# GAT layer: four-slot one-hot ring, re-cut pass loop, and early release of the convolution weights and rows

A Trainium2 kernel in raw Bass, reviewed for correctness before it was run.

## The reference

~~~python
import numpy as np
import jax
import jax.numpy as jnp
def _softmax(x, axis=-1):
    return jax.nn.softmax(x, axis=axis)
def _gelu(x):
    return jax.nn.gelu(x, approximate=True)
def _silu(x):
    return jax.nn.silu(x)
def _sigmoid(x):
    return jax.nn.sigmoid(x)
def _layernorm(x, axis=-1, eps=1e-05):
    m = jnp.mean(x, axis=axis, keepdims=True)
    v = jnp.var(x, axis=axis, keepdims=True)
    return (x - m) / jnp.sqrt(v + eps)
def _scatter_add(tgt, idx, src, axis=0):
    return tgt.at[idx].add(src)
def _segment_sum(src, seg, n):
    return jax.ops.segment_sum(src, seg, n)
kernel_name = 'mk_gnn_preln_d2_gnn_r8_703ef8'
def setup_inputs(seed: int=0):
    np.random.seed(seed)
    _w = jnp.asarray
    def _rec_inputs():
        import jax
        import jax.numpy as jnp
        _gk = jax.random.key(seed)
        x = -0.000124 + 1 * jax.random.normal(jax.random.fold_in(_gk, 1), (6250, 256), jnp.float32)
        _s = jax.random.randint(jax.random.fold_in(_gk, 2), (50000,), 0, 6250, jnp.int32)
        _d = jax.random.randint(jax.random.fold_in(_gk, 3), (50000,), 0, 6250, jnp.int32)
        _loop = jnp.arange(6250, dtype=jnp.int32)
        src = jnp.concatenate([_s, _d, _loop])
        dst = jnp.concatenate([_d, _s, _loop])
        _o = jnp.argsort(dst, stable=True)
        src = src[_o]
        dst = dst[_o]
        edge_weight = jax.random.uniform(jax.random.fold_in(_gk, 12), (106250,), jnp.float32, 0.0, 0.999999)
        return (x, src, dst, edge_weight)
    x, src, dst, edge_weight = _rec_inputs()
    def _L0_gnn_setup():
        import jax, jax.numpy as jnp
        import numpy as np
        N_NODES = 18870
        N_EDGES = 150000
        DIM = 256
        EPS = 1e-05
        def _layer_norm(x, g, b):
            mu = jnp.mean(x, axis=-1, keepdims=True)
            var = jnp.mean(jnp.square(x - mu), axis=-1, keepdims=True)
            return (x - mu) * jax.lax.rsqrt(var + EPS) * g + b
        def _gcn_conv(x, edge_index, edge_weight, W, b):
            n = x.shape[0]
            row, col = (edge_index[0], edge_index[1])
            loop = jnp.arange(n, dtype=row.dtype)
            row = jnp.concatenate([row, loop])
            col = jnp.concatenate([col, loop])
            ew = jnp.concatenate([edge_weight, jnp.ones((n,), dtype=x.dtype)])
            deg = jax.ops.segment_sum(ew, col, num_segments=n)
            dis = jnp.where(deg > 0, jax.lax.rsqrt(jnp.where(deg > 0, deg, 1.0)), 0.0)
            norm = dis[row] * ew * dis[col]
            h = x @ W.T
            msg = h[row] * norm[:, None]
            out = jax.ops.segment_sum(msg, col, num_segments=n)
            return out + b
        def _block(x, edge_index, edge_weight, g, bln, W, b):
            h = _layer_norm(x, g, bln)
            h = _gcn_conv(h, edge_index, edge_weight, W, b)
            h = jax.nn.relu(h)
            return x + h
        key = jax.random.key(seed)
        ks = jax.random.split(key, 8)
        s = 0.05
        return {'x': jax.random.normal(ks[0], (N_NODES, DIM), dtype=jnp.float32), 'edge_index': jax.random.randint(ks[1], (2, N_EDGES), 0, N_NODES, dtype=jnp.int64) if jax.config.jax_enable_x64 else jax.random.randint(ks[1], (2, N_EDGES), 0, N_NODES).astype(jnp.int32), 'edge_weight': jax.random.uniform(ks[2], (N_EDGES,), dtype=jnp.float32), 'ln6_g': jnp.ones((DIM,), jnp.float32), 'ln6_b': jnp.zeros((DIM,), jnp.float32), 'W6': jax.random.normal(ks[3], (DIM, DIM), jnp.float32) * s, 'b6': jnp.zeros((DIM,), jnp.float32), 'ln7_g': jnp.ones((DIM,), jnp.float32), 'ln7_b': jnp.zeros((DIM,), jnp.float32), 'W7': jax.random.normal(ks[4], (DIM, DIM), jnp.float32) * s, 'b7': jnp.zeros((DIM,), jnp.float32), 'Wp': jax.random.normal(ks[5], (DIM, DIM), jnp.float32) * s, 'bp': jnp.zeros((DIM,), jnp.float32)}
    _L0_gnn_all = _L0_gnn_setup()
    _L0_gnn_in = {k: v for k, v in _L0_gnn_all.items() if k in ('ln6_g', 'ln6_b', 'W6', 'b6', 'ln7_g', 'ln7_b', 'W7', 'b7', 'Wp', 'bp')}
    del _L0_gnn_all
    def _L1_gnn_setup():
        import jax, jax.numpy as jnp
        import numpy as np
        N = 1250
        E = 40000
        IN = 256
        H = 4
        C1 = 64
        C2 = 256
        def _segment_softmax(logits, seg, n):
            m = jax.lax.stop_gradient(jax.ops.segment_max(logits, seg, num_segments=n))
            e = jnp.exp(logits - m[seg])
            s = jax.ops.segment_sum(e, seg, num_segments=n)
            return e / (s[seg] + 1e-16)
        def _prelu(x, a):
            return jnp.where(x > 0, x, a * x)
        key = jax.random.key(seed)
        ks = jax.random.split(key, 12)
        g = lambda k, shp: jax.random.normal(k, shp, jnp.float32) * 0.05
        return {'x': jax.random.normal(ks[0], (N, IN), jnp.float32), 'edge_index': jax.random.randint(ks[1], (2, E), 0, N), 'gat_W': g(ks[2], (IN, H * C1)), 'att_src': g(ks[3], (H, C1)), 'att_dst': g(ks[4], (H, C1)), 'gat_bias': jnp.zeros((H * C1,), jnp.float32), 'prelu1_a': jnp.full((H * C1,), 0.25, jnp.float32), 'Wq': g(ks[5], (H * C1, C2)), 'bq': jnp.zeros((C2,), jnp.float32), 'Wk': g(ks[6], (H * C1, C2)), 'bk': jnp.zeros((C2,), jnp.float32), 'Wv': g(ks[7], (H * C1, C2)), 'bv': jnp.zeros((C2,), jnp.float32), 'Wskip': g(ks[8], (H * C1, C2)), 'bskip': jnp.zeros((C2,), jnp.float32), 'prelu2_a': jnp.full((C2,), 0.25, jnp.float32)}
    _L1_gnn_all = _L1_gnn_setup()
    _L1_gnn_in = {k: v for k, v in _L1_gnn_all.items() if k in ('gat_W', 'att_src', 'att_dst', 'gat_bias', 'prelu1_a', 'Wq', 'bq', 'Wk', 'bk', 'Wv', 'bv', 'Wskip', 'bskip', 'prelu2_a')}
    del _L1_gnn_all
    return {'x': x, 'src': src, 'dst': dst, 'edge_weight': edge_weight, 'L0_gnn_ln6_g': _L0_gnn_in['ln6_g'], 'L0_gnn_ln6_b': _L0_gnn_in['ln6_b'], 'L0_gnn_W6': _L0_gnn_in['W6'], 'L0_gnn_b6': _L0_gnn_in['b6'], 'L0_gnn_ln7_g': _L0_gnn_in['ln7_g'], 'L0_gnn_ln7_b': _L0_gnn_in['ln7_b'], 'L0_gnn_W7': _L0_gnn_in['W7'], 'L0_gnn_b7': _L0_gnn_in['b7'], 'L0_gnn_Wp': _L0_gnn_in['Wp'], 'L0_gnn_bp': _L0_gnn_in['bp'], 'L1_gnn_gat_W': _L1_gnn_in['gat_W'], 'L1_gnn_att_src': _L1_gnn_in['att_src'], 'L1_gnn_att_dst': _L1_gnn_in['att_dst'], 'L1_gnn_gat_bias': _L1_gnn_in['gat_bias'], 'L1_gnn_prelu1_a': _L1_gnn_in['prelu1_a'], 'L1_gnn_Wq': _L1_gnn_in['Wq'], 'L1_gnn_bq': _L1_gnn_in['bq'], 'L1_gnn_Wk': _L1_gnn_in['Wk'], 'L1_gnn_bk': _L1_gnn_in['bk'], 'L1_gnn_Wv': _L1_gnn_in['Wv'], 'L1_gnn_bv': _L1_gnn_in['bv'], 'L1_gnn_Wskip': _L1_gnn_in['Wskip'], 'L1_gnn_bskip': _L1_gnn_in['bskip'], 'L1_gnn_prelu2_a': _L1_gnn_in['prelu2_a']}
def reference(x, src, dst, edge_weight, L0_gnn_ln6_g, L0_gnn_ln6_b, L0_gnn_W6, L0_gnn_b6, L0_gnn_ln7_g, L0_gnn_ln7_b, L0_gnn_W7, L0_gnn_b7, L0_gnn_Wp, L0_gnn_bp, L1_gnn_gat_W, L1_gnn_att_src, L1_gnn_att_dst, L1_gnn_gat_bias, L1_gnn_prelu1_a, L1_gnn_Wq, L1_gnn_bq, L1_gnn_Wk, L1_gnn_bk, L1_gnn_Wv, L1_gnn_bv, L1_gnn_Wskip, L1_gnn_bskip, L1_gnn_prelu2_a):
    import jax
    import jax.numpy as jnp
    def _L0_gnn_ref(x, edge_index, edge_weight, ln6_g, ln6_b, W6, b6, ln7_g, ln7_b, W7, b7, Wp, bp):
        import jax, jax.numpy as jnp
        import numpy as np
        N_NODES = 18870
        N_EDGES = 150000
        DIM = 256
        EPS = 1e-05
        def _layer_norm(x, g, b):
            mu = jnp.mean(x, axis=-1, keepdims=True)
            var = jnp.mean(jnp.square(x - mu), axis=-1, keepdims=True)
            return (x - mu) * jax.lax.rsqrt(var + EPS) * g + b
        def _gcn_conv(x, edge_index, edge_weight, W, b):
            n = x.shape[0]
            row, col = (edge_index[0], edge_index[1])
            loop = jnp.arange(n, dtype=row.dtype)
            row = jnp.concatenate([row, loop])
            col = jnp.concatenate([col, loop])
            ew = jnp.concatenate([edge_weight, jnp.ones((n,), dtype=x.dtype)])
            deg = jax.ops.segment_sum(ew, col, num_segments=n)
            dis = jnp.where(deg > 0, jax.lax.rsqrt(jnp.where(deg > 0, deg, 1.0)), 0.0)
            norm = dis[row] * ew * dis[col]
            h = x @ W.T
            msg = h[row] * norm[:, None]
            out = jax.ops.segment_sum(msg, col, num_segments=n)
            return out + b
        def _block(x, edge_index, edge_weight, g, bln, W, b):
            h = _layer_norm(x, g, bln)
            h = _gcn_conv(h, edge_index, edge_weight, W, b)
            h = jax.nn.relu(h)
            return x + h
        x = _block(x, edge_index, edge_weight, ln6_g, ln6_b, W6, b6)
        x = _block(x, edge_index, edge_weight, ln7_g, ln7_b, W7, b7)
        return x @ Wp.T + bp
    def _L1_gnn_ref(x, edge_index, gat_W, att_src, att_dst, gat_bias, prelu1_a, Wq, bq, Wk, bk, Wv, bv, Wskip, bskip, prelu2_a):
        import jax, jax.numpy as jnp
        import numpy as np
        N = 1250
        E = 40000
        IN = 256
        H = 4
        C1 = 64
        C2 = 256
        def _segment_softmax(logits, seg, n):
            m = jax.lax.stop_gradient(jax.ops.segment_max(logits, seg, num_segments=n))
            e = jnp.exp(logits - m[seg])
            s = jax.ops.segment_sum(e, seg, num_segments=n)
            return e / (s[seg] + 1e-16)
        def _prelu(x, a):
            return jnp.where(x > 0, x, a * x)
        n = x.shape[0]
        loops = jnp.arange(n)
        src = jnp.concatenate([edge_index[0], loops])
        dst = jnp.concatenate([edge_index[1], loops])
        h = (x @ gat_W).reshape(n, H, C1)
        a_src = jnp.einsum('nhc,hc->nh', h, att_src)
        a_dst = jnp.einsum('nhc,hc->nh', h, att_dst)
        logits = jax.nn.leaky_relu(a_src[src] + a_dst[dst], negative_slope=0.2)
        alpha = _segment_softmax(logits, dst, n)
        msg = h[src] * alpha[:, :, None]
        x1 = jax.ops.segment_sum(msg, dst, num_segments=n).reshape(n, H * C1) + gat_bias
        x1 = _prelu(x1, prelu1_a)
        q = x1 @ Wq + bq
        k = x1 @ Wk + bk
        v = x1 @ Wv + bv
        s2, d2 = (edge_index[0], edge_index[1])
        scale = 1.0 / jnp.sqrt(jnp.float32(C2))
        logits2 = jnp.einsum('ec,ec->e', q[d2], k[s2]) * scale
        alpha2 = _segment_softmax(logits2, d2, n)
        out = jax.ops.segment_sum(v[s2] * alpha2[:, None], d2, num_segments=n)
        out = out + x1 @ Wskip + bskip
        return _prelu(out, prelu2_a)
    edge_index = jnp.stack([src, dst])
    h = jnp.maximum(_layernorm(x, axis=-1), 0.0)
    x = x + _L0_gnn_ref(h, edge_index, edge_weight, L0_gnn_ln6_g, L0_gnn_ln6_b, L0_gnn_W6, L0_gnn_b6, L0_gnn_ln7_g, L0_gnn_ln7_b, L0_gnn_W7, L0_gnn_b7, L0_gnn_Wp, L0_gnn_bp)
    h = jnp.maximum(_layernorm(x, axis=-1), 0.0)
    x = x + _L1_gnn_ref(h, edge_index, L1_gnn_gat_W, L1_gnn_att_src, L1_gnn_att_dst, L1_gnn_gat_bias, L1_gnn_prelu1_a, L1_gnn_Wq, L1_gnn_bq, L1_gnn_Wk, L1_gnn_bk, L1_gnn_Wv, L1_gnn_bv, L1_gnn_Wskip, L1_gnn_bskip, L1_gnn_prelu2_a)
    return x
_drawn_inputs = setup_inputs
def setup_inputs(seed=0):
    import zlib
    import numpy as np
    out = dict(_drawn_inputs(seed))
    spreads = {'L0_gnn_ln6_g': (1.0, 0.6),
     'L0_gnn_ln6_b': (0.0, 0.1),
     'L0_gnn_b6': (0.0, 0.1),
     'L0_gnn_ln7_g': (1.0, 0.6),
     'L0_gnn_ln7_b': (0.0, 0.1),
     'L0_gnn_b7': (0.0, 0.1),
     'L0_gnn_bp': (0.0, 0.1),
     'L1_gnn_gat_bias': (0.0, 0.1),
     'L1_gnn_prelu1_a': (0.25, 0.6),
     'L1_gnn_bq': (0.0, 2.0),
     'L1_gnn_bk': (0.0, 2.0),
     'L1_gnn_bv': (0.0, 0.1),
     'L1_gnn_bskip': (0.0, 0.1),
     'L1_gnn_prelu2_a': (0.25, 0.6)}
    factors = {'L1_gnn_att_src': 8.0, 'L1_gnn_att_dst': 29.269, 'L1_gnn_Wq': 21.854, 'L1_gnn_Wk': 8.0}
    for name, (base, spread) in spreads.items():
        noise = np.random.default_rng([zlib.crc32(name.encode()), seed]).standard_normal(out[name].shape)
        drawn = base * np.exp(spread * noise) if base else spread * noise
        out[name] = jnp.asarray(drawn.astype(out[name].dtype))
    for name, factor in factors.items():
        out[name] = (out[name] * factor).astype(out[name].dtype)
    return out
~~~

## The kernel before

This version passed the check below.

Parts that the change does not touch are left out, as marked.

~~~python
from contextlib import ExitStack
import concourse.bass as bass
from concourse import mybir
F32 = mybir.dt.float32
I32 = mybir.dt.int32
I16 = mybir.dt.int16
ALU = mybir.AluOpType
ACT = mybir.ActivationFunctionType
P = 128
N = 6250
E = 106250
D = 256
H = 4
HC = D // H
U = 8
GE = U * P
NG = -(-E // GE)
NC = NG * U
NT = -(-N // P)
NP = NT * P
NW = NP + P
ROW = 260
RW = D + 1
AGW = 264
UW = 16
GW = UW * P
NGW = NC // UW
NBW = 4
QW = 4
NLOOP = 8
LN_EPS = 1e-5
BIG = 1.0e30
IOA = bass.IndirectOffsetOnAxis
TW = 6
NCH = -(-NC // P)
TABLE_BITS = (1 << 14) - 1
TABLE_FITS = "the table is worked out from the group's own destinations"
WINDOW_FITS = "a group's windows end less than P nodes after the next group's first node"
class Shared:
    pass
class Tally:
    def __init__(self, eng, sem):
        self.eng, self.sem, self.base, self.k = eng, sem, 0, 0
    def at(self, base):
        self.base, self.k = base, 0
    def chain(self, ins):
        self.k += 1
        ins.then_inc(self.sem, 1)
        self.eng.wait_ge(self.sem, self.base + self.k)
        return ins
def load_pack(nc, m, eng, g):
    both = eng.value_load(m.ctw[0:1, bass.ds(g * TW + TW - 1, 1)]) & TABLE_BITS
    bounded = lambda v, lo, hi: nc.s_assert_within(v, lo, hi, skip_runtime_bounds_check_because=TABLE_FITS)
    return bounded(both & 63, 1, NT), bounded(both >> 6, 0, NT)
def semaphores(nc, c, tag):
# ... lines 56 to 59 left out
    def sem(name):
        sems.append(nc.alloc_semaphore(tag + name))
        return sems[-1]
    c.callback(release)
    return sem
def hold(m, eng):
    eng.sem_inc(m.held[str(eng.engine)], 1)
def window_start(nc, d0, i):
    return nc.s_assert_within(d0 + i * P, 0, NP - 1, skip_runtime_bounds_check_because=WINDOW_FITS)
def load_wide(nc, m, eng, g, keys):
    lim = {"d0": (0, 0, N - 1), "nwin": (1, 1, NT), "base": (2, 0, NGW + NT), "last": (3, 0, N - 1), "xb": (4, 0, NT)}
    return [nc.s_assert_within(eng.value_load(m.ctw[0:1, bass.ds(g * TW + k, 1)]) & TABLE_BITS, lo, hi,
                               skip_runtime_bounds_check_because=TABLE_FITS)
            for k, lo, hi in (lim[n] for n in keys)]
def first_layer(nc, m, a):
    TB = 4
    NTB = NGW // TB
    A = 8
    B = P // A
    LB = 7
    NLB = NT // LB
    GC = 8
    NGC = -(-NGW // GC)
    CW = D + 2
    LD, ST, KN = 32, 32, 10
    NH = NBW * UW
    assert NTB * TB == NGW and NLB * LB == NT
    with ExitStack() as c:
        tag = "g1_"
        sb = lambda n, s, d=F32: c.enter_context(nc.sbuf_tensor(tag + n, s, d))
        sem = semaphores(nc, c, tag)
        psb = lambda n: c.enter_context(nc.psum_tensor(tag + n, [P, 512], F32))
        G = sb("G", [P, NBW, UW, CW])
        with ExitStack() as ids_only:
            dstR = ids_only.enter_context(nc.sbuf_tensor(tag + "dstR", [P, NC], I32))
# ... lines 95 to 116 left out
        with ExitStack() as rows_only:
            h = rows_only.enter_context(nc.sbuf_tensor(tag + "h", [P, NT, RW], F32))
# ... lines 119 to 123 left out
        psW = c.enter_context(nc.psum_tensor(tag + "psW", [P, 2, 512], F32))
# ... lines 125 to 142 left out
        WLOADS = ((m.w6, "W6T"), (m.w7, "W7T"), (m.wp, "WpT"), (m.wv, "Wv"), (m.wsk, "Wskip"))
        NWL = len(WLOADS) + len(m.ROWS) + 1
# ... lines 145 to 172 left out
                    pool.indirect_dma_start(G[:, b, u, 0:width], None, m.t1,
                                            IOA(ap=m.srcI[:, g * UW + u:g * UW + u + 1], axis=0)).then_inc(s_g[b][u // QW], 16)
        @block.sync
        def _(sp):
            for j in range(1, NLB, 2):
                sp.dma_start(h[:, batch(j), 0:D], rows(a["x"])[:, batch(j), :]).then_inc(s_x[j], 16)
            sp.dma_start(m.srcI[:], a["src_cols"]).then_inc(s_si, 16)
            with nc.allow_non_contiguous_dma(reason="first destination of each group"):
                sp.dma_start(d0w[0:1, 0:NGW], a["ends"][0:1, :, 0]).then_inc(s_ld, 16)
            sp.dma_start(m.wF[:, 0:NC], a["w_cols"]).then_inc(s_ld, 16)
            sp.dma_start(dstR[:], a["dst_cols"]).then_inc(s_ld, 16)
            sp.wait_ge(s_set, 2)
            sp.dma_start(m.t1[NP:NW, :], zrow[:, 0, 0:RW]).then_inc(s_z1, 16)
            for j in range(NLB):
                sp.wait_ge(s_nrm2, j + 1)
                sp.dma_start(rows(m.t1)[:, batch(j), :], h[:, batch(j), :]).then_inc(s_t1[j], 16)
            sp.wait_ge(s_sr16, 1)
            sp.dma_start(m.srow.rearrange("(q e) -> q e", e=P), sr16[:]).then_inc(s_srow, 16)
            for k, n in enumerate(m.ROWS):
                sp.dma_start(m.rows[:, k, :], a[n].partition_broadcast(P)).then_inc(s_w, 16)
            for t_, n in WLOADS:
                sp.dma_start(t_[:], a[n].rearrange("(k p) n -> p k n", p=P)).then_inc(s_w, 16)
            sp.dma_start(m.bsk[:], a["bskip"].rearrange("(a n) -> a n", a=1)).then_inc(s_w, 16)
            def sources(b):
                sp.dma_start(srow[:, b % 2, :], m.srow[b * UW * P:(b + 1) * UW * P].partition_broadcast(P)).then_inc(s_sl[b], 16)
            sp.wait_ge(s_srow, 16)
            sources(0)
            sources(1)
            sp.wait_ge(s_set, 2)
            for t_, n in ((m.t3, AGW), (m.xa, D), (m.sk, D), (m.t2, D), (m.x1, RW), (m.t4, RW), (m.qk, RW)):
                sp.dma_start(t_[NP - P:NW, :].rearrange("(k p) n -> p k n", p=P), zrow[:, :, 0:n]).then_inc(s_z, 16)
            sp.dma_start(m.h0[NP:NW, :], zrow[:, 0, 0:D]).then_inc(s_z, 16)
            sp.wait_ge(s_z, 16 * 8)
            sp.wait_ge(s_sums, 2)
            with nc.allow_non_contiguous_dma(reason="the blocks of a group's own rows and columns"):
                for gi in range(TB):
                    sp.dma_start(m.wsum.rearrange("(t g a b) -> g a t b", g=TB, a=A, b=B)[gi],
                                 sums[gi * A:gi * A + A, :, gi, :]).then_inc(s_wst, 16)
# ... lines 211 to 217 left out
            places = m.relrow.rearrange("(c w e) -> w c e", w=P, e=P)
            sp.dma_start(places[:, 0:NC // P, :], rr[:, 0:NC // P, :]).then_inc(s_z, 16)
            sp.dma_start(places[0:NC % P, NC // P, :], rr[0:NC % P, NC // P, :]).then_inc(s_z, 16)
            sp.wait_ge(s_dis, 1)
            with nc.allow_non_contiguous_dma(reason="a column of the table"):
                sp.dma_start(rows(m.t1)[:, :, D], dis[:]).then_inc(s_col, 16)
            for b in range(2, NBW):
                sp.wait_ge(s_lh, b - 1)
                sources(b)
            sp.wait_ge(s_col, 16)
            sp.wait_ge(s_w, 16 * NWL)
            def load(n, start):
                sp.dma_start(own[:], m.t1[bass.ds(start, P), :]).then_inc(s_own, 16)
# ... lines 231 to 260 left out
        def _(dve):
# ... lines 262 to 315 left out
            for t in range(NTB):
# ... lines 317 to 323 left out
                dve.wait_ge(s_v, y.base + y.k)
                nc.vector.tensor_tensor(four(hi[:, t % 2], A), four(hi[:, t % 2], A), each(m.wF[:, 0:NC], A), ALU.mult).then_inc(s_hi, 1)
            y.chain(nc.vector.memset(zero[:], 0.0))
            y.chain(nc.vector.tensor_tensor(spw[0:1, 0:NGW], d0w[0:1, 1:NGW + 1], d0w[0:1, 0:NGW], ALU.subtract))
# ... lines 328 to 387 left out
            for k in range(NGC):
# ... lines 389 to 398 left out
                if k == 0:
                    dve.wait_ge(s_pt, 1)
                nc.vector.tensor_tensor(hi3, hi3, each(psT[:, 0:NGW], NT), ALU.mult).then_inc(s_hi2, 1)
            dve.wait_ge(s_mm2, NGC)
            y.chain(nc.vector.tensor_scalar(deg[:], psO[:, 0:NT], 1.0, None, ALU.add))
# ... lines 404 to 660 left out
def second_layer(nc, m, a_in):
# ... lines 662 to 664 left out
    LD, ST, KN = 48, 32, 5
    with ExitStack() as c:
        sb = lambda n, s, d=F32: c.enter_context(nc.sbuf_tensor(tag + n, s, d))
        sem = semaphores(nc, c, tag)
        psb = lambda n: c.enter_context(nc.psum_tensor(tag + n, [P, 512], F32))
        G = sb("G", [P, NBW, UW, D])
# ... lines 671 to 692 left out
        WLOADS = ((gw, "gat_W"), (gwT, "gat_WT"), (att, "att"), (wqT, "WqT"), (wkb, "WkTb"))
# ... lines 694 to 838 left out
        def _(pe):
            def products():
                pe.wait_ge(s_d0, 1)
                nc.tensor.matmul(psG[:, 0:NGW], m.ones[0:1, :], d0f[:], start=True, stop=True).then_inc(s_rel, 1)
                pe.wait_ge(s_w, 16 * (len(WLOADS) + 1))
                for k in range(2):
                    for j in range(2):
# ... lines 846 to 861 left out
            def multiply(n, r, out, rhs, width, ready, done):
                pe.wait_ge(ready, n + 1)
                hold(m, pe)
                nc.tensor.matmul(out[:, 0:width], lt[:, r, 0:P], rhs[:, 0, 0:width], start=True, stop=False)
                nc.tensor.matmul(out[:, 0:width], lt[:, r, P:2 * P], rhs[:, 1, 0:width], start=False, stop=True).then_inc(done, 1)
            def step(n, j):
                if j == 0:
# ... lines 869 to 911 left out
        def _(act):
# ... lines 913 to 923 left out
            def result(n):
# ... lines 925 to 927 left out
                hold(m, act)
                nc.scalar.activation(t3[:], psG[:, 0:AGW], ACT.Copy, scale=rd[:, 0:1]).then_inc(s_res, 1)
            act.wait_ge(s_zero, 1)
            act.sem_inc(s_ev, 1)
            with act.Fori(0, NGW) as k:
                nwin, past = load_pack(nc, m, act, k)
                base = past + k
                with act.Fori(0, nwin) as i:
                    w = base + i
                    node(w)
                    act.wait_ge(s_ohu, (w + 2) * UW)
                    hold(m, act)
                    nc.scalar.activation(stage[:], ps[:, 0:D], ACT.Copy).then_inc(s_ev, 1)
                    result(w)
                act.sem_inc(s_done, 1)
            base, = load_wide(nc, m, act, NGW, ("base",))
            node(base)
            result(base)
def gat_layer(nc, m):
    tag = "g3_"
    LD, ST, NQ = 16, 48, UW // QW
    GL = UW * 16
    SW = HC + 1
    with ExitStack() as c:
        sb = lambda n, s, d=F32: c.enter_context(nc.sbuf_tensor(tag + n, s, d))
        sem = semaphores(nc, c, tag)
        psb = lambda n, s: c.enter_context(nc.psum_tensor(tag + n, s, F32))
        G, Gp = sb("G", [P, NBW, UW, AGW]), sb("Gp", [P, 2, UW, AGW])
        oh, ohT = sb("oh", [P, 2, UW, P]), sb("ohT", [P, UW, P])
        relx, relz, scol, stage = sb("relx", [P, UW]), sb("relz", [P, UW]), sb("scol", [P, H]), sb("stage", [P, AGW])
        win, winx, mkr = sb("win", [P, 2, H]), sb("winx", [P, H]), sb("mkr", [H, 2, 3 * (P + 1)])
        relb = sb("relb", [P, 2, UW * P], I16)
        L, F, W, M, W2 = (sb(n, [P, H, UW]) for n in ("L", "F", "W", "M", "W2"))
        T, z, mkx = sb("T", [P, 2, H, UW]), sb("z", [P, H, UW + 1]), sb("mkx", [P, 2, H, UW])
        run, In, Lb, Out = sb("run", [H, P + 1]), sb("In", [H, P]), sb("Lb", [H, P + 1]), sb("Out", [H, P])
        pf, rec, e = sb("pf", [1, H]), sb("rec", [P, AGW]), sb("e", [P, 2, H])
        v, v2, t4, lt, q_ = sb("v", [P, D]), sb("v2", [P, D]), sb("t4r", [P, RW]), sb("lt", [P, 2, P]), sb("q", [P, RW])
        skip = sb("skip", [P, D])
        mx, ls, m2, ab, sm, rs = (sb(n, [P, H]) for n in ("mx", "ls", "m2", "ab", "sm", "rs"))
        psA, psP, ps, psN, psO, psR = (psb("psA", [P, 512]), psb("psP", [P, 512]), psb("ps", [P, 512]), psb("psN", [P, 512]),
                                       psb("psO", [P, 512]), psb("psR", [P, 512]))
        psW, psK = psb("psW", [P, 512]), psb("psK", [P, 512])
        psB = psR[:, 256:256 + 2 * H].rearrange("p (j h) -> p j h", j=2)
        psF = psN[:, 272:272 + H]
        p = psP[:, 0:H * UW].rearrange("p (h u) -> p h u", h=H)
        s_g = [sem(f"gath{b}") for b in range(NBW)]
        s_mk = [sem(f"mk{b}") for b in range(2)]
        s_win = [sem(f"win{b}") for b in range(2)]
        s_rb = [sem(f"rb{b}") for b in range(2)]
        (s_zero, s_relx, s_oh, s_hT, s_pa, s_aq, s_pw, s_agx, s_ev, s_scol, s_pf, s_mkx, s_L, s_F, s_s1, s_rt, s_run, s_Lb, s_In,
         s_s2, s_cpy, s_bt, s_edge, s_W2, s_M, s_z, s_exp, s_lastM, s_gp, s_xch, s_xoh, s_xpa, s_xpu, s_xwin, s_own,
         s_node, s_ex, s_exn, s_e, s_used, s_red, s_x1, s_turn, s_lt, s_prod, s_res, s_st) = (sem(n) for n in (
             "zero", "relx", "oh", "hT", "pa", "aq", "pw", "agx", "ev", "scol", "pf", "mkx", "L", "F", "s1", "rt", "run", "Lb", "In",
             "s2", "cpy", "bt", "edge", "W2", "M", "z", "exp", "lastM", "gp", "xch", "xoh", "xpa", "xpu", "xwin", "own",
             "node", "ex", "exn", "e", "used", "red", "x1", "turn", "lt", "prod", "res", "st"))
        block = c.enter_context(nc.Block())
        heads = lambda t_: t_.rearrange("p u (h c) -> p u h c", h=H)
        uh = lambda t_: t_.rearrange("p h u -> p u h")
        flat = lambda t_: t_.rearrange("p h u -> p (h u)")
        cols = lambda t_, k: t_[:, bass.ds(k * UW, UW)]
        KN = 9
        def passes(eng, body):
            body(0, 0, 0, 0, None)
            with nc.Fori(0, (NGW - 1) // NLOOP, engines=bass.OrderedEngineSet([eng.engine]), hint_back_edge=True) as t:
                past = None
                for j in range(1, NLOOP + 1):
                    past = body(t * NLOOP + j, t * (NLOOP // NBW) + j // NBW, t * (NLOOP // 2) + j // 2, j % NBW, past)
            past = None
            for k in range((NGW - 1) // NLOOP * NLOOP + 1, NGW + 1):
                past = body(k, k // NBW, k // 2, k % NBW, past)
        def parts(k):
            if not isinstance(k, int):
                return True, True, True
            return k < NGW, k >= 1, k + 1 < NGW
        @block.gpsimd
        def _(pool):
            nc.gpsimd.memset(run[:], -BIG)
            nc.gpsimd.memset(Lb[:], -BIG)
            nc.gpsimd.memset(t4[:], 1.0)
            nc.gpsimd.memset(stage[:], 0.0).then_inc(s_zero, 1)
            for g in range(NGW):
                b = g % NBW
                if g >= NBW:
                    pool.wait_ge(s_gp, (g - NBW + 1) * NQ)
                for u in range(UW):
                    pool.indirect_dma_start(G[:, b, u, :], None, m.t3, IOA(ap=m.srcI[:, g * UW + u:g * UW + u + 1],
                                                                           axis=0)).then_inc(s_g[b], 16)
        @block.sync
        def _(sp):
# ... lines 1017 to 1030 left out
            def places(k, b):
                sp.dma_start(relb[:, b % 2, :], m.relrow[bass.ds(k * (UW * P), UW * P)].partition_broadcast(P)).then_inc(s_rb[b % 2], 16)
            def window(k, r):
                d0, = load_wide(nc, m, sp, k, ("d0",))
                sp.dma_start(win[:, r, :], m.t3[bass.ds(d0, P), ROW:AGW]).then_inc(s_win[r], 16)
            def row_masks(k, r):
                sp.dma_start(mkr[:, r, :], m.rmask[bass.ds(k * (3 * (P + 1)), 3 * (P + 1))].partition_broadcast(H)).then_inc(s_mk[r], 16)
            def body(k, kq, kh, b, past):
                logits, agg, lead = parts(k)
                if lead:
# ... lines 1041 to 1048 left out
                if logits:
                    d0, = load_wide(nc, m, sp, k, ("d0",))
                    nwin, xb = load_pack(nc, m, sp, k)
                    with sp.If(nwin > 1):
                        with sp.Fori(1, nwin) as i:
                            sp.wait_ge(s_xpa, xb + i)
                            hold(m, sp)
                            sp.dma_start(winx[:], m.t3[bass.ds(window_start(nc, d0, i), P), ROW:AGW]).then_inc(s_xwin, 16)
                if not isinstance(k, int) or k + 2 < NGW:
                    sp.wait_ge(s_s1, k + 1)
# ... lines 1059 to 1066 left out
                        with sp.Fori(1, nwin) as i:
                            turn(base + i, window_start(nc, d0, i), window_start(nc, d0, i - 1))
            sp.sem_inc(s_xpa, 1)
            sp.sem_inc(s_st, ST)
            for k in range(2):
                places(k, k)
                window(k, k)
            row_masks(0, 0)
            load(0)
            passes(sp, body)
            base, last = load_wide(nc, m, sp, NGW, ("base", "last"))
            store(base, last)
            sp.wait_ge(s_st, (base + 2) * ST)
            hold(m, sp)
        @block.vector
        def _(dve):
            y = Tally(dve, s_node)
            def one_hot(k, b, q):
                if not (isinstance(k, int) and k < 2):
                    dve.wait_ge(s_aq, (k - 2) * NQ + q + 1)
                    hold(m, dve)
                us = slice(q * QW, q * QW + QW)
                nc.vector.tensor_tensor(oh[:, b % 2, us, :], m.iota[:].unsqueeze(1).broadcast_to([P, QW, P]),
                                        relx[:, us].unsqueeze(2).broadcast_to([P, QW, P]), ALU.is_equal).then_inc(s_oh, 1)
            def turned_hot(b, value, q):
                dve.wait_ge(s_rb[b % 2], value)
                hold(m, dve)
                nc.vector.tensor_scalar(ohT[:, q * QW:q * QW + QW, :].rearrange("p u e -> p (u e)"),
                                        relb[:, b % 2, q * QW * P:(q + 1) * QW * P], m.iotap[:, 0:1], None,
                                        ALU.is_equal).then_inc(s_hT, 1)
            def extra_turned(b, i, fill):
                nc.vector.tensor_scalar(ohT[:].rearrange("p u e -> p (u e)"), relb[:, b % 2, :], m.steps[:, bass.ds(i, 1)],
                                        m.iotap[:, 0:1], ALU.subtract, ALU.is_equal).then_inc(s_xoh, 1)
                dve.wait_ge(s_xoh, fill + 1)
                hold(m, dve)
            def extra_hot(k, i, fill, ch):
                nc.vector.tensor_scalar(relz[:], cols(m.relW, k), m.steps[:, bass.ds(i, 1)], None, ALU.subtract).then_inc(s_xch, 1)
                dve.wait_ge(s_xch, ch + 1)
                for u in range(UW):
                    last = nc.vector.tensor_scalar(ohT[:, u, :], m.iota[:], relz[:, u:u + 1], None, ALU.is_equal)
                last.then_inc(s_xoh, 1)
# ... lines 1108 to 1110 left out
            def node_maxima(n):
# ... lines 1112 to 1116 left out
                y.k += 1
                nc.vector.tensor_tensor(ls[:], mine[:, :, HC], rec[:, ROW:AGW], ALU.add).then_inc(s_node, 1)
                y.chain(nc.vector.tensor_scalar(mx[:], sums[:, :, HC], 0.0, -BIG, ALU.is_equal, ALU.mult))
                y.k += 1
# ... lines 1121 to 1125 left out
            def node_factors(n):
# ... lines 1127 to 1132 left out
                y.chain(nc.vector.reciprocal(rs[:], sm[:]))
                nc.vector.tensor_tensor(e[:], e[:], rs[:].unsqueeze(1).broadcast_to([P, 2, H]), ALU.mult).then_inc(s_e, 1)
            def node_rows(n):
                y.at(n * KN + 8)
# ... lines 1137 to 1147 left out
            def node_prelu(n):
                dve.wait_ge(s_st, n * ST + ST)
                hold(m, dve)
                nc.vector.scalar_tensor_tensor(t4[:, 0:D], v[:], 0.0, m.row("prelu1"), ALU.min, ALU.mult).then_inc(s_x1, 1)
                dve.wait_ge(s_x1, n * 2 + 1)
                hold(m, dve)
# ... lines 1154 to 1182 left out
            def weigh(b, q):
                us = slice(q * QW, q * QW + QW)
                part = lambda t_: heads(t_[:, :, 0:ROW])[:, us, :, 0:HC]
                nc.vector.tensor_tensor(part(Gp[:, b % 2]), part(G[:, b]), uh(p)[:, us].unsqueeze(3).broadcast_to([P, QW, H, HC]),
                                        ALU.mult).then_inc(s_gp, 1)
            def body(k, kq, kh, b, past):
                logits, agg, lead = parts(k)
                r = b % 2
# ... lines 1191 to 1205 left out
                if lead:
                    dve.wait_ge(s_oh, k * NQ + NQ)
                    hold(m, dve)
                    nc.vector.tensor_copy(relx[:], cols(m.relW, k + 1)).then_inc(s_relx, 1)
# ... lines 1210 to 1254 left out
                if logits:
# ... lines 1256 to 1258 left out
                    nc.vector.tensor_tensor(T[:], edge.unsqueeze(2).broadcast_to([P, 2, H, UW]),
                                            psB.unsqueeze(3).broadcast_to([P, 2, H, UW]), ALU.add).then_inc(s_edge, 1)
                    dve.wait_ge(s_edge, k + 1)
                    if agg:
# ... lines 1263 to 1277 left out
                if logits:
                    if not (isinstance(k, int) and k < 2):
                        dve.wait_ge(s_aq, (k - 1) * NQ)
                    if agg:
                        dve.wait_ge(s_agx, xb1 + 1)
                    hold(m, dve)
                    nc.vector.tensor_tensor(Gp[:, r, :, ROW:AGW], uh(M[:]),
                                            cols(m.lastE, k).unsqueeze(2).broadcast_to([P, UW, H]), ALU.mult).then_inc(s_lastM, 1)
                    dve.wait_ge(s_exp, k + 1)
                    hold(m, dve)
# ... lines 1288 to 1302 left out
        def _(pe):
            def score(k, kh, b, q):
                if q == 0:
                    pe.wait_ge(s_win[b % 2], kh * 16 + 16)
                pe.wait_ge(s_hT, k * NQ + q + 1)
                hold(m, pe)
                for u in range(q * QW, q * QW + QW):
# ... lines 1310 to 1319 left out
            def node_multiply(n):
# ... lines 1321 to 1325 left out
                for j in range(2):
                    nc.tensor.matmul(psK[:, 0:D], lt[:, j, :], m.wsk[:, j, :], start=(j == 0), stop=False)
                nc.tensor.matmul(psK[:, 0:D], m.ones[0:1, :], m.bsk[:], start=False, stop=True).then_inc(s_prod, 1)
            def body(k, kq, kh, b, past):
                logits, agg, lead = parts(k)
                b1 = (b - 1) % 2
                nwin1, xb1, n1 = 1, 0, 0
                if agg:
                    nwin1, xb1 = past or load_pack(nc, m, pe, k - 1)
                    n1 = xb1 + (k - 1)
                def add(q):
                    if q == 0:
                        pe.wait_ge(s_ev, n1 + 1)
                        pe.wait_ge(s_pw, k)
                    pe.wait_ge(s_gp, (k - 1) * NQ + q + 1)
                    hold(m, pe)
                    for u in range(q * QW, q * QW + QW):
                        if u == UW - 1:
                            pe.wait_ge(s_scol, k)
                            for h in range(H):
                                nc.tensor.matmul(ps[0:1, h * SW:h * SW + SW], scol[:, h:h + 1], stage[:, h * SW:h * SW + SW],
                                                 start=False, stop=False)
                        last = nc.tensor.matmul(ps[:, 0:AGW], oh[:, b1, u, :], Gp[:, b1, u, :], start=(u == 0), stop=(u == UW - 1))
                    last.then_inc(s_aq, 1)
                if agg:
                    pe.wait_ge(s_exp, k)
                    hold(m, pe)
                    nc.tensor.matmul(psF, m.ones[0:1, :], pf[:], start=True, stop=True).then_inc(s_pf, 1)
                    nc.tensor.matmul(psW[:], m.ident[:], m.rows[:, 0:2, :], start=True, stop=True)
                nwin, xb = load_pack(nc, m, pe, k)
                if logits:
                    with pe.If(nwin > 1):
                        with pe.Fori(1, nwin) as i:
                            e0 = xb + i - 1
                            pe.wait_ge(s_xoh, xb + xb1 + i)
                            hold(m, pe)
                            pe.wait_ge(s_xwin, e0 * 16 + 16)
                            hold(m, pe)
                            for u in range(UW):
                                last = nc.tensor.matmul(psA[:, u * H:u * H + H], ohT[:, u, :], winx[:], start=True, stop=True)
                            last.then_inc(s_xpa, 1)
# ... lines 1367 to 1408 left out
        def _(act):
# ... lines 1410 to 1429 left out
            def finish(n):
                act.wait_ge(s_red, n + 1)
                hold(m, act)
                nc.scalar.activation(stage[:], ps[:, 0:AGW], ACT.Copy).then_inc(s_ev, 1)
            def masks(k):
                nc.scalar.activation(mkx[:], m.mk01[:, bass.ds(k, 1)].rearrange("p a j u -> p (a j) u")
                                     .unsqueeze(2).broadcast_to([P, 2, H, UW]), ACT.Copy).then_inc(s_mkx, 1)
            def body(k, kq, kh, b, past):
                logits, agg, lead = parts(k)
                nwin1, xb1, n1 = 1, 0, 0
# ... lines 1440 to 1451 left out
                if logits:
# ... lines 1453 to 1458 left out
                    if not (isinstance(k, int) and k < 2):
                        act.wait_ge(s_aq, (k - 1) * NQ)
                    if agg:
                        act.wait_ge(s_agx, xb1 + 1)
                    hold(m, act)
                    nc.scalar.activation(heads(Gp[:, b % 2, :, 0:ROW])[:, :, :, HC], uh(z[:, :, 0:UW]), ACT.Exp).then_inc(s_pw, 1)
                if agg:
                    act.wait_ge(s_aq, k * NQ)
                    finish(n1)
                if agg:
# ... lines 1469 to 1489 left out
def transformer_layer(nc, m):
    tag = "g4_"
    LD, ST, NQ = 32, 16, UW // QW
    GL = QW * 16
    with ExitStack() as c:
        sb = lambda n, s, d=F32: c.enter_context(nc.sbuf_tensor(tag + n, s, d))
        sem = semaphores(nc, c, tag)
        psb = lambda n, s: c.enter_context(nc.psum_tensor(tag + n, s, F32))
        G = sb("G", [P, NBW, UW, RW])
# ... lines 1499 to 1523 left out
        cols = lambda t_, k: t_[:, bass.ds(k * UW, UW)]
        def passes(eng, body):
            past = None, None
            for k in range(3):
# ... lines 1528 to 1541 left out
        def _(pool):
# ... lines 1543 to 1545 left out
            for g in range(NGW):
# ... lines 1547 to 1549 left out
                for u in range(UW):
                    if g >= NBW and u % QW == 0:
                        pool.wait_ge(s_aq, (g - NBW) * NQ + u // QW + 1)
                    pool.indirect_dma_start(G[:, b, u, :], None, m.t4, IOA(ap=m.srcI[:, g * UW + u:g * UW + u + 1],
                                                                           axis=0)).then_inc(s_g[b][u // QW], 16)
# ... lines 1555 to 1843 left out
        def _(pe):
# ... lines 1845 to 1850 left out
            def node_multiply(n):
# ... lines 1852 to 1855 left out
                last.then_inc(s_prod, 1)
            def body(k, kq, kh, b, past):
                logits, chain, agg, lead = parts(k)
                b2, r, r1 = (b - 2) % NBW, b % 2, (b - 1) % 2
# ... lines 1860 to 1864 left out
                def score(u):
                    if u % QW == 0:
                        pe.wait_ge(s_hT, k * NQ + u // QW + 1)
                    if u >= 2 or not (isinstance(k, int) and k == 0):
                        pe.wait_ge(s_pu, k * UW + u - 1)
                    nc.tensor.matmul(psA[:, u % 2, 0:RW], ohT[:, u, :], win[:, r, :], start=True, stop=True).then_inc(s_pa, 1)
                def add(u):
                    if u % QW == 0:
                        pe.wait_ge(s_gp, (k - 2) * NQ + u // QW + 1)
                    if u == UW - 1:
                        pe.wait_ge(s_ev, n2 + 1)
# ... lines 1876 to 1879 left out
                    if u % QW == QW - 1:
                        last.then_inc(s_aq, 1)
                def row_turn():
                    pe.wait_ge(s_s1, k)
# ... lines 1884 to 1891 left out
                def carry_factor():
                    pe.wait_ge(s_exp, k)
                    hold(m, pe)
                    nc.tensor.matmul(psF, m.ones[0:1, :], p[0:1, r1, UW:UW + 1], start=True, stop=True).then_inc(s_pf, 1)
                if agg:
                    with pe.If(nwin2 < 2):
# ... lines 1898 to 1916 left out
                if logits:
                    with pe.If(nwin > 1):
                        with pe.Fori(1, nwin) as i:
# ... lines 1920 to 1923 left out
                            for u in range(UW):
                                if u >= 2:
                                    pe.wait_ge(s_xpu, e0 * (UW + 1) + u - 1)
                                    hold(m, pe)
                                nc.tensor.matmul(psA[:, u % 2, 0:RW], ohx[:, u, :], winx[:], start=True, stop=True).then_inc(s_xpa, 1)
                            pe.wait_ge(s_xpu, e0 * (UW + 1) + UW)
                            hold(m, pe)
# ... lines 1931 to 1950 left out
        def _(act):
# ... lines 1952 to 1955 left out
            def finish(n, r):
                act.wait_ge(s_x1, n + 1)
                hold(m, act)
                nc.scalar.activation(stage[:], ps[:, r, 0:RW], ACT.Copy).then_inc(s_ev, 1)
            def weigh(us, src, r, s_to):
                for u in us:
                    last = nc.scalar.activation(src[:, u, :], src[:, u, :], ACT.Copy, scale=p[:, r, u:u + 1])
                last.then_inc(s_to, 1)
            def weigh_quad(q, b, r):
                weigh(range(q * QW, q * QW + QW), oh[:, b], r, s_gp)
            def body(k, kq, kh, b, past):
                logits, chain, agg, lead = parts(k)
                b1, r1, r = (b - 1) % 4, (b - 1) % 2, b % 2
# ... lines 1969 to 1988 left out
                if agg:
                    act.wait_ge(s_aq, (k - 1) * NQ)
                    finish(n2, r)
                if agg:
                    with act.If(nwin2 > 1):
                        with act.Fori(1, nwin2) as i:
                            act.wait_ge(s_xoh, xb + nwin - 1 + xb2 + i)
                            hold(m, act)
                            weigh(range(UW), ohx, r, s_xop)
                            node(n2 + i)
                            act.wait_ge(s_agx, xb2 + i + 1)
                            hold(m, act)
                            finish(n2 + i, r)
                return nwin, xb
            act.wait_ge(s_zero, 1)
            act.sem_inc(s_ev, 1)
            passes(act, body)
            base, = load_wide(nc, m, act, NGW, ("base",))
            node(base)
def build(nc, a, out):
    with ExitStack() as c:
        sb = lambda n, s, d=F32: c.enter_context(nc.sbuf_tensor(n, s, d))
        m = Shared()
        m.ROWS = ("g6", "c6", "b6", "g7", "c7", "b7", "bp", "gat_bias", "prelu1", "prelu2", "bv")
        m.ident, m.ones, m.iota = sb("ident", [P, P]), sb("ones", [P, P]), sb("iota", [P, P])
        m.iotap, m.eps = sb("iotap", [P, 1]), sb("eps", [P, 1])
        m.srcI, m.relW = sb("srcI", [P, NC], I32), sb("relW", [P, NC + UW])
        m.mk01, m.mkFL = sb("mk01", [P, NGW, 2, UW]), sb("mkFL", [P, NGW, 2, UW])
        m.steps, m.rcolW = sb("steps", [P, NT]), sb("rcolW", [P, NGW + 1])
        m.ctw = sb("ctw", [1, NGW * TW + TW], I32)
        m.wv, m.wsk = (sb(n, [P, 2, D]) for n in ("wv", "wsk"))
        m.bsk = sb("bsk", [1, D])
        m.rows = sb("rows", [P, len(m.ROWS), D])
        m.row = lambda n: m.rows[:, m.ROWS.index(n), :]
        dram = lambda n, s: nc.dram_tensor(n, s, F32, kind="Internal").ap()
        m.x, m.out = a["x"], out
        m.xa, m.h0, m.t2, m.sk = (dram(n, (NW, D)) for n in ("xa", "h0", "t2", "sk"))
        m.t1, m.x1 = dram("t1", (NW, RW)), dram("x1", (NW, RW))
        m.wsum, m.degd = dram("wsum", (NGW * P,)), dram("degd", (NP,))
        m.t3, m.t4, m.qk = dram("t3", (NW, AGW)), dram("t4", (NW, RW)), dram("qk", (NW, RW))
        m.rmask = dram("rmask", (NGW * 3 * (P + 1),))
        m.srow = nc.dram_tensor("srow", (NBW * UW * P,), I16, kind="Internal").ap()
        m.relrow = nc.dram_tensor("relrow", (NCH * P * P,), I16, kind="Internal").ap()
        m.held = {str(e.engine): c.enter_context(nc.semaphore(f"held{k}"))
                  for k, e in enumerate((nc.sync, nc.scalar, nc.vector, nc.tensor, nc.gpsimd))}
        with ExitStack() as first:
            sb = lambda n, s, d=F32: first.enter_context(nc.sbuf_tensor(n, s, d))
            m.lastE, m.wF, m.first = sb("lastE", [P, NC]), sb("wF", [P, NC + UW]), sb("first", [P, NT])
            m.w6, m.w7, m.wp = (sb(n, [P, 2, D]) for n in ("w6", "w7", "wp"))
            m.gw, m.wqk, m.bqk = sb("gw", [P, 2, AGW]), sb("wqk", [P, 2, D + 1]), sb("bqk", [1, D + 1])
            first_layer(nc, m, a)
            second_layer(nc, m, a)
            gat_layer(nc, m)
        transformer_layer(nc, m)
def kernel(**inputs):
    import numpy as np
    import concourse.bacc as bacc
    from concourse.bass_utils import run_bass_kernel_spmd as run
    i = {k: np.asarray(v) for k, v in inputs.items()}
    L0 = lambda n: i["L0_gnn_" + n]
    L1 = lambda n: i["L1_gnn_" + n]
    pad = NC * P - E
    dst = np.concatenate([np.full(1, -2, np.int32), i["dst"], np.full(pad, -1, np.int32), np.full(1, -3, np.int32)])
    src = np.concatenate([i["src"], np.zeros(pad, np.int32)])
    w = np.concatenate([i["edge_weight"], np.zeros(pad, np.float32)])
    cols = lambda v: np.ascontiguousarray(v.reshape(NGW, P, UW).transpose(1, 0, 2).reshape(P, NC))
    per = lambda v, e: v.reshape(NGW, P, UW)[:, :, e]
    after = per(dst[2:], UW - 1).copy()
    after[:, -1] = -3
    ends = np.stack([per(dst[1:-1], 0), per(dst[1:-1], UW - 1), per(dst[:-2], 0), after])
# ... lines 2059 to 2074 left out
    aps = {k[:-3]: nc.dram_tensor(k, v.shape, mybir.dt.from_np(v.dtype), kind="ExternalInput").ap() for k, v in ins.items()}
    out = nc.dram_tensor("out", (NW, D), F32, kind="ExternalOutput").ap()
# ... lines 2077 to 2079 left out
~~~

## The change

The GAT layer's aggregation one-hots get four slots instead of two, so VectorE can build them further ahead of TensorE. To make room, the parameter rows, edge weights and weight matrices that only the two convolution layers use move into an inner scope, which is released before `gat_layer`. The pass loop now runs three groups statically, so the rolled body always has a group `k + 1 - NBW` to wait for. Row loads go through `m.row(n)`, which finds each row in either the long-lived or the early tensor.

~~~diff
--- before.py
+++ after.py
@@ -187,10 +187,10 @@
                 sp.wait_ge(s_nrm2, j + 1)
                 sp.dma_start(rows(m.t1)[:, batch(j), :], h[:, batch(j), :]).then_inc(s_t1[j], 16)
             sp.wait_ge(s_sr16, 1)
             sp.dma_start(m.srow.rearrange("(q e) -> q e", e=P), sr16[:]).then_inc(s_srow, 16)
-            for k, n in enumerate(m.ROWS):
-                sp.dma_start(m.rows[:, k, :], a[n].partition_broadcast(P)).then_inc(s_w, 16)
+            for n in m.ROWS:
+                sp.dma_start(m.row(n), a[n].partition_broadcast(P)).then_inc(s_w, 16)
             for t_, n in WLOADS:
                 sp.dma_start(t_[:], a[n].rearrange("(k p) n -> p k n", p=P)).then_inc(s_w, 16)
             sp.dma_start(m.bsk[:], a["bskip"].rearrange("(a n) -> a n", a=1)).then_inc(s_w, 16)
             def sources(b):
@@ -952,9 +952,9 @@
         sb = lambda n, s, d=F32: c.enter_context(nc.sbuf_tensor(tag + n, s, d))
         sem = semaphores(nc, c, tag)
         psb = lambda n, s: c.enter_context(nc.psum_tensor(tag + n, s, F32))
         G, Gp = sb("G", [P, NBW, UW, AGW]), sb("Gp", [P, 2, UW, AGW])
-        oh, ohT = sb("oh", [P, 2, UW, P]), sb("ohT", [P, UW, P])
+        oh, ohT = sb("oh", [P, NBW, UW, P]), sb("ohT", [P, UW, P])
         relx, relz, scol, stage = sb("relx", [P, UW]), sb("relz", [P, UW]), sb("scol", [P, H]), sb("stage", [P, AGW])
         win, winx, mkr = sb("win", [P, 2, H]), sb("winx", [P, H]), sb("mkr", [H, 2, 3 * (P + 1)])
         relb = sb("relb", [P, 2, UW * P], I16)
         L, F, W, M, W2 = (sb(n, [P, H, UW]) for n in ("L", "F", "W", "M", "W2"))
@@ -986,15 +986,17 @@
         flat = lambda t_: t_.rearrange("p h u -> p (h u)")
         cols = lambda t_, k: t_[:, bass.ds(k * UW, UW)]
         KN = 9
         def passes(eng, body):
-            body(0, 0, 0, 0, None)
-            with nc.Fori(0, (NGW - 1) // NLOOP, engines=bass.OrderedEngineSet([eng.engine]), hint_back_edge=True) as t:
+            past = None
+            for k in range(3):
+                past = body(k, k // NBW, k // 2, k % NBW, past)
+            with nc.Fori(0, (NGW - 4) // NLOOP, engines=bass.OrderedEngineSet([eng.engine]), hint_back_edge=True) as t:
                 past = None
-                for j in range(1, NLOOP + 1):
+                for j in range(3, NLOOP + 3):
                     past = body(t * NLOOP + j, t * (NLOOP // NBW) + j // NBW, t * (NLOOP // 2) + j // 2, j % NBW, past)
             past = None
-            for k in range((NGW - 1) // NLOOP * NLOOP + 1, NGW + 1):
+            for k in range((NGW - 4) // NLOOP * NLOOP + 3, NGW + 1):
                 past = body(k, k // NBW, k // 2, k % NBW, past)
         def parts(k):
             if not isinstance(k, int):
                 return True, True, True
@@ -1081,13 +1083,13 @@
         @block.vector
         def _(dve):
             y = Tally(dve, s_node)
             def one_hot(k, b, q):
-                if not (isinstance(k, int) and k < 2):
-                    dve.wait_ge(s_aq, (k - 2) * NQ + q + 1)
+                if not (isinstance(k, int) and k < NBW):
+                    dve.wait_ge(s_aq, (k - NBW) * NQ + q + 1)
                     hold(m, dve)
                 us = slice(q * QW, q * QW + QW)
-                nc.vector.tensor_tensor(oh[:, b % 2, us, :], m.iota[:].unsqueeze(1).broadcast_to([P, QW, P]),
+                nc.vector.tensor_tensor(oh[:, b % NBW, us, :], m.iota[:].unsqueeze(1).broadcast_to([P, QW, P]),
                                         relx[:, us].unsqueeze(2).broadcast_to([P, QW, P]), ALU.is_equal).then_inc(s_oh, 1)
             def turned_hot(b, value, q):
                 dve.wait_ge(s_rb[b % 2], value)
                 hold(m, dve)
@@ -1344,9 +1346,9 @@
                             pe.wait_ge(s_scol, k)
                             for h in range(H):
                                 nc.tensor.matmul(ps[0:1, h * SW:h * SW + SW], scol[:, h:h + 1], stage[:, h * SW:h * SW + SW],
                                                  start=False, stop=False)
-                        last = nc.tensor.matmul(ps[:, 0:AGW], oh[:, b1, u, :], Gp[:, b1, u, :], start=(u == 0), stop=(u == UW - 1))
+                        last = nc.tensor.matmul(ps[:, 0:AGW], oh[:, (b - 1) % NBW, u, :], Gp[:, b1, u, :], start=(u == 0), stop=(u == UW - 1))
                     last.then_inc(s_aq, 1)
                 if agg:
                     pe.wait_ge(s_exp, k)
                     hold(m, pe)
@@ -2008,19 +2010,20 @@
 def build(nc, a, out):
     with ExitStack() as c:
         sb = lambda n, s, d=F32: c.enter_context(nc.sbuf_tensor(n, s, d))
         m = Shared()
-        m.ROWS = ("g6", "c6", "b6", "g7", "c7", "b7", "bp", "gat_bias", "prelu1", "prelu2", "bv")
+        m.ROWS = ("gat_bias", "prelu1", "prelu2", "bv", "g6", "c6", "b6", "g7", "c7", "b7", "bp")
+        m.LATER = 4
         m.ident, m.ones, m.iota = sb("ident", [P, P]), sb("ones", [P, P]), sb("iota", [P, P])
         m.iotap, m.eps = sb("iotap", [P, 1]), sb("eps", [P, 1])
         m.srcI, m.relW = sb("srcI", [P, NC], I32), sb("relW", [P, NC + UW])
         m.mk01, m.mkFL = sb("mk01", [P, NGW, 2, UW]), sb("mkFL", [P, NGW, 2, UW])
         m.steps, m.rcolW = sb("steps", [P, NT]), sb("rcolW", [P, NGW + 1])
         m.ctw = sb("ctw", [1, NGW * TW + TW], I32)
         m.wv, m.wsk = (sb(n, [P, 2, D]) for n in ("wv", "wsk"))
         m.bsk = sb("bsk", [1, D])
-        m.rows = sb("rows", [P, len(m.ROWS), D])
-        m.row = lambda n: m.rows[:, m.ROWS.index(n), :]
+        m.rows = sb("rows", [P, m.LATER, D])
+        m.row = lambda n: m.rows[:, m.ROWS.index(n), :] if n in m.ROWS[:m.LATER] else m.early[:, m.ROWS.index(n) - m.LATER, :]
         dram = lambda n, s: nc.dram_tensor(n, s, F32, kind="Internal").ap()
         m.x, m.out = a["x"], out
         m.xa, m.h0, m.t2, m.sk = (dram(n, (NW, D)) for n in ("xa", "h0", "t2", "sk"))
         m.t1, m.x1 = dram("t1", (NW, RW)), dram("x1", (NW, RW))
@@ -2032,13 +2035,17 @@
         m.held = {str(e.engine): c.enter_context(nc.semaphore(f"held{k}"))
                   for k, e in enumerate((nc.sync, nc.scalar, nc.vector, nc.tensor, nc.gpsimd))}
         with ExitStack() as first:
             sb = lambda n, s, d=F32: first.enter_context(nc.sbuf_tensor(n, s, d))
-            m.lastE, m.wF, m.first = sb("lastE", [P, NC]), sb("wF", [P, NC + UW]), sb("first", [P, NT])
-            m.w6, m.w7, m.wp = (sb(n, [P, 2, D]) for n in ("w6", "w7", "wp"))
+            m.lastE = sb("lastE", [P, NC])
             m.gw, m.wqk, m.bqk = sb("gw", [P, 2, AGW]), sb("wqk", [P, 2, D + 1]), sb("bqk", [1, D + 1])
-            first_layer(nc, m, a)
-            second_layer(nc, m, a)
+            with ExitStack() as convolutions:
+                sb = lambda n, s, d=F32: convolutions.enter_context(nc.sbuf_tensor(n, s, d))
+                m.early = sb("early", [P, len(m.ROWS) - m.LATER, D])
+                m.wF, m.first = sb("wF", [P, NC + UW]), sb("first", [P, NT])
+                m.w6, m.w7, m.wp = (sb(n, [P, 2, D]) for n in ("w6", "w7", "wp"))
+                first_layer(nc, m, a)
+                second_layer(nc, m, a)
             gat_layer(nc, m)
         transformer_layer(nc, m)
 def kernel(**inputs):
     import numpy as np
~~~

## The check

The check is the build for the chip, then a run in the instruction-level simulator with its race detector on. The run must end, and the outputs must be finite and agree with the reference within bounds. The ways it can end:

A. it passes
B. a data race: two accesses to the same memory (SBUF, PSUM or DRAM) that nothing orders, a PSUM bank conflict among them
C. a semaphore race: a wait that different increments can meet, or an increment or clear that is not ordered with a wait and can change what the wait sees
D. deadlock or hang: instructions wait on each other for ever, whether the build finds the cycle, the simulator stops, or the run times out
E. NaN or inf turns up in an output or on the way
F. wrong values: finite, but they differ from the reference by more than the check allows
G. a read of memory that was never written or still holds another tile's data, or an access out of bounds
H. the build refuses the kernel: no space, an operand or instruction that the hardware rules do not allow, or a check of the builder such as low-precision accumulation
I. the chip stops the program with an error

## The review, before the run

**Sizes.** NGW = 52, NC = 832, NT = 49.
- The inner scope frees 7168 (early rows) + 3392 (`wF`) + 196 (`first`) + 6144 (`w6`, `w7`, `wp`) = 16900 bytes per partition.
- Two more `oh` slots cost 16384 bytes, so GAT fits. The convolution layers keep the same total.

**Rows.** `m.early` exists before `first_layer` issues its loads.
- There are still 11 row loads, so `NWL` is unchanged, and SP waits for the full `16 * NWL`.
- The four retained rows are those named for GAT and the transformer. `m.rows[:, 0:2, :]` in the GAT matmul into `psW` still reads two loaded rows.
- `lastE`, `wqk` and `bqk` stay alive. Reuse of the freed bytes follows the layer boundary, as other layer tensors already do. No visible GAT line reads `wF`, `first` or `w6`.

**`oh` ring.** VectorE writes slot `b % NBW` and PE reads `(b - 1) % NBW`, which is group k-1.
- Reuse waits for `s_aq >= (k - NBW) * NQ + q + 1`, which is quarter q of the slot's previous user. This is right.
- Static groups 0..3 need no wait. The first rolled call, `one_hot(4)`, waits for 1.
- The old, stronger wait could have ordered other things in passing. `Gp` keeps its own `s_aq >= (k - 1) * NQ` waits on VectorE and ScalarE, and `stage` keeps `s_aq >= k * NQ`. `scol` should be ordered through `s_pf`, although that code is not visible.

**Loop arithmetic.** For j = 3..10, `j // NBW`, `j // 2` and `j % NBW` give the right `kq`, `kh` and `b`. `past` is reset on entry to and exit from the rolled loop. Groups 0..2, 3..50 and 51..52 are each visited once.

**Least trusted: the last rolled group.** Before, the rolled loop ended at k = 48. Now t = 5, j = 10 gives k = 50.
- `parts` returns all True for a symbolic k. That is right for `lead`, since 51 < 52.
- SP has another guard: `if not isinstance(k, int) or k + 2 < NGW:`. A symbolic k always enters it. Before, k = 50 was a Python int and skipped it, because 52 < 52 is false.
- The prologue loads `places` and `window` for groups 0 and 1, and both have two slots. The guarded block, which waits on `s_s1 >= k + 1`, must therefore prefetch k + 2. At k = 50 it fetches group 52, which does not exist.

The addresses stay in range, so the build should accept it.
- `relrow` has 7·16384 = 114688 elements and the read ends at 53·2048 = 108544. `ctw` has 53 entries.
- `relrow` is written only up to 832·128 = 106496, exactly where this read starts, so the data was never written. It is int16 and lands in `relb[:, 0]`, which nobody reads again, so values should stay right.

The extra DMAs raise `s_rb[0]` and `s_win[0]` to 27·16, while the last consumer waits for 26·16.
- SP's final wait is on `s_st` only. The Trainium skill's DMA page says that completion is not FIFO per issuing engine; whether a later store's semaphore covers these two loads is not worked out here.
- The layer then leaves its block and `release` gives the semaphores back. The next layer counts from zero, so a clear is very likely there. If a later store's semaphore does not cover these two loads, their two increments are not ordered before that clear or before waits on a recycled semaphore.
- The same DMAs write SBUF that the transformer layer reuses, so a data race is the close alternative. A bound of `(NGW - 5) // NLOOP` would have kept group 50 static.

It passes only if the detector takes the later stores to cover these two loads, or ignores unawaited DMAs at a layer boundary. No deadlock: `s_s1 >= 51` is reached.

Chances: A 0.31, B 0.20, C 0.32, D 0.02, E 0.01, F 0.03, G 0.07, H 0.03, I 0.01.

Forecast: C

## The result

The version read memory that it had not written, or went out of bounds.

~~~text
RuntimeError: Attempt to read data for DRAM tensor relrow accessed memory that's uninitialized
~~~

## The repair

A later version passed the same check. Against the failing version:

~~~diff
--- before.py
+++ after.py
@@ -984,24 +984,24 @@
         heads = lambda t_: t_.rearrange("p u (h c) -> p u h c", h=H)
         uh = lambda t_: t_.rearrange("p h u -> p u h")
         flat = lambda t_: t_.rearrange("p h u -> p (h u)")
         cols = lambda t_, k: t_[:, bass.ds(k * UW, UW)]
         KN = 9
         def passes(eng, body):
             past = None
             for k in range(3):
                 past = body(k, k // NBW, k // 2, k % NBW, past)
-            with nc.Fori(0, (NGW - 4) // NLOOP, engines=bass.OrderedEngineSet([eng.engine]), hint_back_edge=True) as t:
+            with nc.Fori(0, (NGW - 6) // NLOOP, engines=bass.OrderedEngineSet([eng.engine]), hint_back_edge=True) as t:
                 past = None
                 for j in range(3, NLOOP + 3):
                     past = body(t * NLOOP + j, t * (NLOOP // NBW) + j // NBW, t * (NLOOP // 2) + j // 2, j % NBW, past)
             past = None
-            for k in range((NGW - 4) // NLOOP * NLOOP + 3, NGW + 1):
+            for k in range((NGW - 6) // NLOOP * NLOOP + 3, NGW + 1):
                 past = body(k, k // NBW, k // 2, k % NBW, past)
         def parts(k):
             if not isinstance(k, int):
                 return True, True, True
             return k < NGW, k >= 1, k + 1 < NGW
         @block.gpsimd
         def _(pool):
             nc.gpsimd.memset(run[:], -BIG)
             nc.gpsimd.memset(Lb[:], -BIG)
~~~

## Which parts matter

Each of these was run through the same check:

- only the part of the repair at lines 993 to 993 (from `with nc.Fori(0, (NGW - 4) // NLOOP, engines=bass.OrderedEngineSet([eng`) of the failing version: deadlocked ("DeadlockException: Deadlock detected! / simulate(): machine quiescent with 5 timeline(s) still parked — deadlock: /   core 0 I-11349: parked on SemWait { wait: SyncWait { sync_type: semaphore, id: 143, ant_name: Some("g3_gp"), wait_mode: sem_ge_imm, wait_value: Some(176), wait_reg: None }, receive_overhead_ns: 8 }")
- only the part of the repair at lines 998 to 998 (from `for k in range((NGW - 4) // NLOOP * NLOOP + 3, NGW + 1):`) of the failing version: read memory that it had not written, or went out of bounds, as before

## Why

The fault is the new cut of the pass loop in `gat_layer`, taken together with a guard that the change left alone.

**The cut.** E = 106250 gives NC = 832 and NGW = 52. The failing version rolls `nc.Fori(0, (NGW - 4) // NLOOP, ...)`, which is 48 // 8 = 6 trips, with `j` from 3 to 10. The last trip has t = 5 and covers k = 43..50. The version before rolled 51 // 8 = 6 trips with `j` from 1 to 8, so its rolled part ended at k = 48. Groups 49 to 52 were Python ints.

**The guard.** SP's body contains `if not isinstance(k, int) or k + 2 < NGW:`. An int 50 fails it, because 52 < 52 is false. In the rolled loop `k` is not an int, so the first half is true on every trip. The block therefore runs for k = 50 and works ahead to group 52, while the groups are 0..51. Past its wait on `s_s1`, the body of the block is left out. However, SP's prologue calls `places` for groups 0 and 1, and `relb` has two slots, so a fetch for k + 2 fits, and the error names the tensor that `places` reads.

**The read.** `places(52, 0)` reads `m.relrow` from 52 · 2048 = 106496 to 108544. The tensor holds 7 · 128 · 128 = 114688 elements, so the access is in bounds. The first layer writes it in two DMAs:
- `places[:, 0:NC // P, :]` fills six blocks of 16384, up to 98304.
- `places[0:NC % P, NC // P, :]` adds 64 · 128 = 8192, up to 106496.

The stray read starts exactly where the writing stopped. The simulator refuses it as `relrow accessed memory that's uninitialized`.

**The repair.** Both lines change (NGW - 4) to (NGW - 6). Now 46 // 8 = 5 trips cover k = 3..42, and the static tail runs 43..52. Group 50 is an int again, and the guard skips it. The fetch is no longer issued, so this is a cure and not a silenced check. The guard still holds only while the last rolled k is at most NGW - 3.

The runs of parts show that the two lines belong together.
- **Tail start alone:** the six trips still reach k = 50, and the same error returns.
- **Trip count alone:** the rolled part ends at 42 and the tail starts at 51, so bodies 43..50 are never issued. The run then parks on `g3_gp` at 176. That value matches Pool's `(g - NBW + 1) * NQ` at g = 47, which needs group 43 weighed. The calls of `weigh` are left out. If each body weighs its own group, as VectorE's wait on `s_exp` at k + 1 suggests, bodies 0..42 bring `s_gp` to 172 and no further. In body 51 VectorE cannot pass `dve.wait_ge(s_edge, k + 1)`, which wants 52 with at most 44 increments made. The exact lines where the other four timelines park are not printed.

The four-slot `oh` ring, the split of `m.ROWS` and the inner `ExitStack` are unchanged in the version that passes, so they have no part in the fault.

Not settled: whether NGW - 6 rather than NGW - 5 matters for some other lookahead, since both give five trips here. Also open is whether the stray fetch would have raised a second complaint later, because the run stopped at this one.

## On a chip

The stray read of `relrow` itself would probably do no harm: it stays inside the tensor and brings stale int16 values into a `relb` slot that no visible line reads for group 52. If the block also fetches a window for group 52, its address comes from a `ctw` entry whose contents are not shown, with the runtime bounds check skipped. This rests on the code; it was not run.

## The review in hindsight

The review named the cause in full: the symbolic `k` at 50, the guard, the fetch of group 52, and a read that begins at 106496 where the writes end. It then chose letter C and gave G only 0.07.

The step that went wrong is what the review drew from "so the data was never written. It is int16 and lands in `relb[:, 0]`, which nobody reads again, so values should stay right." Nothing in that passage is shown to be false, but the review weighed the unwritten read by whether a later instruction consumes the value. The DMA is itself a read of DRAM, and the check objected there.

Order would also have decided it. The fetch is issued in the body of group 50. The semaphore and SBUF reuse that the review feared comes only after the layer's block has ended. Asked for the first failure, the two numbers already on the page pointed to G.

The suggested bound `(NGW - 5) // NLOOP` gives the same five trips as the repair when used in both lines; that spelling was not run.

## What to carry to other kernels

When a loop is re-cut between a rolled part and a static tail, recompute the last rolled index and test it against every lookahead guard in the body. A guard of the form `not isinstance(k, int) or k + 2 < NGW` is always true in the rolled part, so it is safe only if that last index is at most NGW - 3. Change the trip count and the tail's start together: one alone deadlocked here and the other left the fault in place. Here a prefetch of DRAM data that was never written failed this check at the fetch, although no visible line uses the result.
